# A change to a kernel

A Trainium2 kernel in raw Bass. Each change is traced through the code before it is run; then its result is given, and at the end why.

## The inputs

The reference program's inputs, by name, type and shape:

~~~text
x: float32 [3125, 256]
src: int32 [50000]
dst: int32 [50000]
edge_type_8: int32 [50000]
edge_weight: float32 [50000]
L0_gnn_weight: float32 [8, 8192]
L0_ffn_gamma: float32 [256]
L0_ffn_beta: float32 [256]
L0_ffn_Wr: float32 [256, 8]
L0_ffn_br: float32 [8]
L0_ffn_W1: float32 [8, 256, 512]
L0_ffn_b1: float32 [8, 512]
L0_ffn_W2: float32 [8, 512, 256]
L0_ffn_b2: float32 [8, 256]
~~~

## The kernel

This version passes the check below. Parts that the changes do not touch are left out, as marked.

~~~python
from contextlib import ExitStack
import numpy as np
import concourse.bass as bass
from concourse import mybir
F32 = mybir.dt.float32
F32R = mybir.dt.float32r
I32 = mybir.dt.int32
U32 = mybir.dt.uint32
ALU = mybir.AluOpType
ACT = mybir.ActivationFunctionType
AX = mybir.AxisListType
P = 128
N, D = 3125, 256
E = 50000
R = 8
NB = 8
SB = D // NB
X, H = 8, 512
DC, HC = D // P, H // P
EPS = 1e-5
TN = 125
NT = N // TN
GT = 3
NG = NT // GT
SLOT = P
# ... lines 26 to 31 stand in the diff
LEAST = (4, 3, 3)
ECP = EC + QC * max(LEAST)
RING = 4
LAG = 2
THIRD = 21846
NEVER = 4096
FAR = 1.0e4
# ... lines 39 to 43 left out
assert all(a <= b for a, b in zip(PIECES, LEAST)) and ECP <= EB * P and len(PARTS) % 2 == 0
assert NT * TN == N and NG * GT + 1 == NT and sorted(ORDER) == list(range(NT))
def build_program(nc, x, src, dst, rel, norm, gnn_w, gamma, beta, wr, br, w1, b1, w2, b2,
                  starts_f, starts_i, least, out):
    y = nc.dram_tensor("y_rows", [N * R, D], F32).ap()
    y_nodes = y.rearrange("(n r) d -> n (r d)", r=R)
    top = ExitStack()
    with top:
        def sb(stack, name, shape, dt=F32):
            return stack.enter_context(nc.sbuf_tensor(name, shape, dt))
        def sem(name):
            return top.enter_context(nc.semaphore(name))
        bank = [top.enter_context(nc.psum_tensor(f"bank{i}", [P, 512], F32)) for i in range(8)]
        row_t = sb(top, "row_t", [P, ECP], I32)
        dst_t = sb(top, "dst_t", [P, ECP])
        norm_t = sb(top, "norm_t", [P, ECP])
        ident = sb(top, "ident", [P, P])
        iota = sb(top, "iota", [P, TN])
        starts = sb(top, "starts", [P, NT])
        starts_r = sb(top, "starts_r", [1, 32], I32)
        span_lo = sb(top, "span_lo", [1, 32], I32)
        span_n = sb(top, "span_n", [1, 32], I32)
        gam = sb(top, "gam", [P, DC])
        bet = sb(top, "bet", [P, DC])
        wr_s = sb(top, "wr_s", [P, DC, X])
        br_s = sb(top, "br_s", [P, X])
        b1_s = sb(top, "b1_s", [P, X, HC])
        b2_s = sb(top, "b2_s", [X, D])
        iota8 = sb(top, "iota8", [P, X])
        zero_r = sb(top, "zero_r", [P, TN + 1], F32R)
        mv = sb(top, "mv", [P, FULL + 1, 2])
# ... lines 75 to 83 stand in the diff
        with ExitStack() as early:
            xall = sb(early, "xall", [P, FULL + 1, D])
            stat_x = sb(early, "stat_x", [P, FULL + 1, 6])
            xnorm = sb(early, "xnorm", [P, 2, D])
            wbh = sb(early, "wbh", [P, DC, R, P], F32R)
# ... lines 89 to 95 stand in the diff
            e_rel = sb(early, "e_rel", [P, EB, P], I32)
            e_norm = sb(early, "e_norm", [P, EB, P])
            rowf = sb(early, "rowf", [P, EB, P])
            dstf = sb(early, "dstf", [P, EB, P])
            diag = sb(early, "diag", [P, 2, P])
            iota_t = sb(early, "iota_t", [NT, EC])
            hit = sb(early, "hit", [NT, EC])
            hit2 = sb(early, "hit2", [NT, EC])
            ones = sb(early, "ones", [P, NT])
            mnmx = sb(early, "mnmx", [P, 2, EB])
            ends = sb(early, "ends", [NT, 2])
            least_s = sb(early, "least_s", [NT, 1])
            lohi = sb(early, "lohi", [NT, 4])
            lohi_i = sb(early, "lohi_i", [NT, 2], I32)
        w1h = sb(top, "w1h", [P, DC, X, H], F32R)
        w1l = sb(top, "w1l", [P, DC, X, H], F32R)
        w2h = sb(top, "w2h", [P, HC, X, D], F32R)
        w2l = sb(top, "w2l", [P, HC, X, D], F32R)
        gath = sb(top, "gath", [P, QC * RING, D])
        idx = sb(top, "idx", [P, QC * RING], I32)
        m_s = sb(top, "m_s", [P, 2 * QC, TN])
        iota_s = sb(top, "iota_s", [P, TN])
        xtf = sb(top, "xtf", [P, DC, COLS])
        xth = sb(top, "xth", [P, 2, DC, COLS], F32R)
        xtl = sb(top, "xtl", [P, 2, DC, COLS], F32R)
# ... lines 121 to 126 left out
        ixf = sb(top, "ixf", [P, GT, X])
        dlt = sb(top, "dlt", [P, GT])
        tnh = sb(top, "tnh", [P, GT])
        w12 = sb(top, "w12", [P, 2, GT])
# ... lines 131 to 141 stand in the diff
        diag_rdy = sem("diag_rdy")
        pe_edge = sem("pe_edge")
        span_col = sem("span_col")
        span_rdy = sem("span_rdy")
# ... lines 146 to 148 left out
        wb_h = sem("wb_h")
        wb_l = sem("wb_l")
        xp_t = sem("xp_t")
        xp_h = sem("xp_h")
        xp_l = sem("xp_l")
# ... lines 154 to 162 stand in the diff
        landed = sem("landed")
        m_used = sem("m_used")
        m_rdy = sem("m_rdy")
        iota_rdy = sem("iota_rdy")
# ... lines 167 to 185 left out
        bank_y, bank_tp = bank[0:4], bank[4:6]
        bank_h, bank_o, bank_acc, bank_t = bank[0:3], bank[3:6], bank[6], bank[7]
        gnn_v = gnn_w.rearrange("r (b i o) -> b i r o", b=NB, i=SB)
        w1_v = w1.rearrange("e (c p) h -> e p c h", p=P)
        w2_v = w2.rearrange("e (c p) d -> e p c d", p=P)
        n_small = 10
        full_rows = E // P
        rest_e = E - full_rows * P
        eb_full = full_rows // P
        eb_rest = full_rows - eb_full * P
        def part_of(engine, g, k, part, parts):
# ... lines 197 to 253 stand in the diff
                    start = sp.value_load(starts_r[0:1, bass.ds(g * GT + k, 1)], min_val=0, max_val=N - TN)
                    sp.dma_start(out[bass.ds(start, TN), :], x1[0:TN, par, k, :]).then_inc(st_out[k], 16)
            def load_group(g, tiles):
                sp.wait_ge(t_made, g * 4 - 2)
# ... lines 258 to 260 left out
            with sp.Fori(0, (NG - 2) // 2) as i:
# ... lines 262 to 268 left out
            sp.wait_ge(st_out[0], 16 * (NG + 2))
            for k in range(1, GT):
                sp.wait_ge(st_out[k], 16 * (NG + 1))
        @block.gpsimd
        def _(pool):
            pool.memset(ident[:, :], 0.0).then_inc(pool_const, 1)
            pool.wait_ge(pool_const, 1)
            pool.affine_select(out=ident[:, :], in_=ident[:, :], compare_op=ALU.not_equal, fill=1.0,
                               base=0, pattern=[[-1, P]], channel_multiplier=1).then_inc(pool_const, 1)
            pool.iota(iota[:, :], pattern=[[1, TN]], base=0, channel_multiplier=0,
                      allow_small_or_imprecise_dtypes=True).then_inc(pool_const, 1)
            pool.iota(iota8[:, :], pattern=[[1, X]], base=0, channel_multiplier=0,
# ... lines 281 to 286 stand in the diff
            with pool.Fori(0, NT) as i:
                n = pool.value_load(span_n[0:1, bass.ds(i, 1)], min_val=min(LEAST), max_val=NEVER)
                pool.reg_add(total, total, n)
            pool.reg_alu(total, total, RING.bit_length() - 1, ALU.logical_shift_right)
            turns = pool.snap(total, min_val=NT * min(LEAST) // RING, max_val=NEVER * NT)
            col = pool.alloc_register("col")
            left = pool.alloc_register("left")
            at = pool.alloc_register("at")
# ... lines 295 to 302 stand in the diff
                c = pool.snap(col, min_val=0, max_val=ECP - QC)
                own = slice(QC * j, QC * j + QC)
                pool.tensor_copy(idx[:, own], row_t[:, bass.ds(c, QC)]).then_inc(idx_rdy, 1)
                pool.reg_add(col, col, QC)
                pool.reg_sub(left, left, 1)
                with pool.If_eq(left, 0):
                    pool.reg_add(at, at, 1)
                    a = pool.snap(at, min_val=0, max_val=NT)
                    pool.reg_load(col, span_lo[0:1, bass.ds(a, 1)])
                    pool.reg_load(left, span_n[0:1, bass.ds(a, 1)])
                pool.wait_ge(idx_rdy, turn * RING + j + 1)
                if not first:
                    pool.wait_ge(land[(j - LAG) % RING], (turn + (1 if j >= LAG else 0)) * (16 * QC))
                pool.sem_inc(landed, 1)
                for s in range(QC * j, QC * j + QC):
# ... lines 318 to 326 left out
            for j in range(LAG):
                pool.wait_ge(land[RING - LAG + j], turns * (16 * QC))
                pool.sem_inc(landed, 1)
            for j in range(RING):
                pool.wait_ge(land[j], turns * (16 * QC))
        @block.tensor
        def _(pe):
            def split_mm(outp, stat_h, stat_l, mov_h, mov_l, start, stop):
                pe.matmul(outp, stat_h, mov_h, start=start, stop=False)
                pe.matmul(outp, stat_h, mov_l, start=False, stop=False)
                return pe.matmul(outp, stat_l, mov_h, start=False, stop=stop)
            pe.sem_inc(y2_mm, GT)
            pe.sem_inc(m_used, QC + 1)
            pe.wait_ge(pool_const, 2)
            pe.wait_ge(edge_f, 3)
            for b, t in enumerate((rowf, dstf, e_norm)):
                for k in range(EB):
                    last = pe.transpose(bank[b][:, k * P:(k + 1) * P], t[:, k, :], ident[:, :])
# ... lines 345 to 359 stand in the diff
                                        xnorm[:, par, c * P:(c + 1) * P], ident[:, :])
                last.then_inc(xp_t, 1)
            def mul_y(t, par):
# ... lines 363 to 392 stand in the diff
            def sum_part(g, k, part, parts, m_set):
                if part == 0:
                    if not (isinstance(g, int) and g == 0 and k == 0):
                        pe.wait_ge(x1_rdy, g * GT + k)
# ... lines 397 to 399 left out
                with pe.Fori(0, n):
                    b = pe.snap(batch, min_val=0, max_val=NEVER * NT)
# ... lines 402 to 404 left out
                    for j in range(QC):
                        pe.wait_ge(m_rdy, b * QC + j + 1)
                        pe.matmul(bank_acc[0:TN, 0:D], m_s[:, m_set * QC + j, :],
                                  gath[:, bass.ds(s * QC + j, 1), :].rearrange("p a d -> p (a d)"),
# ... lines 409 to 417 left out
            def turn_over(g, first, tiles):
                pe.wait_ge(z_rdy, g + 1)
                t_free(g, first // 2)
                for k in range(first, min(first + 2, tiles)):
                    for c in range(DC):
                        at = (k - first) * D + c * P
                        last = pe.transpose(bank_t[:, at:at + TN], xz[0:TN, k, c * P:(c + 1) * P], ident[0:TN, 0:TN])
                last.then_inc(t_made, 1)
            def route(g, tiles):
# ... lines 427 to 429 left out
                for k in range(tiles):
                    for c in range(DC):
                        last = pe.matmul(bank_t[0:TN, k * X:(k + 1) * X], xtf[:, c, k * SLOT:k * SLOT + TN],
                                         wr_s[:, c, :], start=(c == 0), stop=(c == DC - 1))
                last.then_inc(t_made, 1)
            def turn_weights(g, tiles):
                t_free(g, (tiles + 1) // 2 + 1)
                pe.wait_ge(wf_rdy, g + 1)
                for k in range(tiles):
                    last = pe.transpose(bank_t[0:X, k * SLOT:k * SLOT + TN], wfull[0:TN, k, :], ident[0:TN, 0:TN])
                last.then_inc(t_made, 1)
# ... lines 441 to 446 left out
            def up(g, par, e, tiles):
# ... lines 448 to 450 left out
                for hc in range(HC):
                    back = 2 if e == 0 and hc < 2 else 3
                    if not (isinstance(g, int) and g * X * HC + e * HC + hc < back):
                        pe.wait_ge(h_act, g * (X * HC) + (e * HC + hc + 1 - back))
                    for c in range(DC):
                        f = slice(hc * P, (hc + 1) * P)
                        last = split_mm(bank_h[(e + hc) % 3][:, 0:cols], w1h[:, c, e, f], w1l[:, c, e, f],
                                        xth[:, par, c, 0:cols], xtl[:, par, c, 0:cols], c == 0, c == DC - 1)
                    last.then_inc(h_mm, 1)
            def down(g, e, tiles):
                pe.wait_ge(h_split, g * (X * HC) + e * HC + HC)
                for k in range(tiles):
# ... lines 463 to 469 left out
                    for hc in range(HC):
                        f = slice(k * SLOT, k * SLOT + TN)
                        last = split_mm(bank_o[k][0:TN, 0:D], hh[:, e % 2, hc, f], hl[:, e % 2, hc, f],
                                        w2h[:, hc, e, :], w2l[:, hc, e, :], hc == 0, hc == HC - 1)
                    last.then_inc(y2_mm, 1)
            def experts(g, par, tiles, ahead):
                for e in range(X):
                    for place in ("up", "down"):
# ... lines 478 to 490 left out
                                up(g + 1, 1 - par, 0, ahead)
                        else:
                            if e == 0:
                                turn_weights(g, tiles)
# ... lines 495 to 500 stand in the diff
            turn_over(0, 0, GT)
            turn_over(0, 2, GT)
            route(0, GT)
            pe.wait_ge(w_l, 2 * X)
            up(0, 0, 0, GT)
            with pe.Fori(0, (NG - 2) // 2) as i:
# ... lines 507 to 512 left out
        def _(act):
            act.dma_start(starts_r[:, 0:NT], starts_i).then_inc(ld_small, 16)
            act.dma_start(starts[:, :], starts_f.partition_broadcast(P)).then_inc(ld_small, 16)
            act.wait_ge(fill, 1)
            for b in range(NB):
                c, q = b * SB // P, b * SB % P
                act.dma_start(wraw[q:q + SB, c, :, q:q + SB], gnn_v[b]).then_inc(ld_wb, 16)
            act.dma_start(ends[:, 0:1], starts_f.rearrange("(n a) -> n a", a=1)).then_inc(ld_small, 16)
            act.dma_start(least_s[:, :], least.rearrange("(n a) -> n a", a=1)).then_inc(ld_small, 16)
            with nc.allow_non_contiguous_dma(reason="small parameters, once"):
                act.dma_start(gam[:, :], gamma.rearrange("(c p) -> p c", p=P)).then_inc(ld_small, 16)
                act.dma_start(bet[:, :], beta.rearrange("(c p) -> p c", p=P)).then_inc(ld_small, 16)
                act.dma_start(b1_s[:, :, :].rearrange("p e c -> p (e c)"),
                              b1.rearrange("e (c p) -> p (e c)", p=P)).then_inc(ld_small, 16)
            act.dma_start(wr_s[:, :, :], wr.rearrange("(c p) e -> p c e", p=P)).then_inc(ld_small, 16)
            act.dma_start(br_s[:, :], br.partition_broadcast(P)).then_inc(ld_small, 16)
# ... lines 529 to 573 stand in the diff
                    act.wait_ge(st_out[k], g * 16)
                act.activation(x1[0:TN, par, k, :], bank_acc[0:TN, 0:D], ACT.Copy).then_inc(x1_rdy, 1)
            def gelu(g, e, tiles):
                cols = tiles * SLOT
                if not (isinstance(g, int) and g == 0 and e < 2):
                    act.wait_ge(y2_mm, g * (GT * X) + ((e - 1) * tiles + GT if e else 0))
                for hc in range(HC):
                    act.wait_ge(h_mm, g * (X * HC) + e * HC + hc + 1)
# ... lines 582 to 588 left out
            def experts(g, par, tiles, ahead):
                for e in range(X):
# ... lines 591 to 594 left out
                        gelu(g + 1, 0, ahead)
                    for place in ("up", "down"):
                        k, part = PARTS.get((e, place), (GT, 0))
# ... lines 598 to 606 stand in the diff
                for par in range(2):
                    experts(i * 2 + par, par, GT, GT)
            experts(NG - 2, 0, GT, GT)
# ... lines 610 to 612 left out
        def _(dve):
            seq = dve.alloc_register("dve_steps")
            dve.reg_mov(seq, 0)
            def chain(*steps):
                for step in steps:
                    step().then_inc(dve_seq, 1)
                    dve.reg_add(seq, seq, 1)
                    dve.wait_ge(dve_seq, dve.snap(seq, min_val=0, max_val=1 << 20))
                    dve.sem_inc(dve_go, 1)
            def rsqrt_steps(rows, n):
# ... lines 623 to 634 left out
            def each(tiles, f):
                def step():
                    for k in range(tiles):
                        last = f(k)
                    return last
                return step
            def statistics(rows, tiles, source, stat, a=1.0, b=EPS):
                chain(
                    each(tiles, lambda k: dve.bn_stats(stat[0:rows, k, :], source(k))),
                    each(tiles, lambda k: dve.bn_aggr(mv[0:rows, k, :], stat[0:rows, k, :])),
                    lambda: dve.tensor_scalar(ve[0:rows, 0:tiles], mv[0:rows, 0:tiles, 1], a, b, ALU.mult,
                                              ALU.add),
                    *rsqrt_steps(rows, tiles),
                )
# ... lines 649 to 651 left out
            dve.sem_inc(y2_add, GT)
            dve.memset(wraw[:, :, :, :], 0.0).then_inc(fill, 1)
# ... lines 654 to 657 left out
            dve.memset(e_norm[:, EB - 1, :], 0.0).then_inc(fill, 1)
            dve.memset(ones[:, :], 1.0)
            dve.memset(zero_r[:, :].bitcast(F32), 0.0)
            dve.memset(span_lo[:, :], 0)
            dve.memset(span_n[:, :], NEVER)
            dve.wait_ge(ld_edge, 16 * 12)
            dve.tensor_copy(rowf[:, :, :], e_src[:, :, :])
            dve.tensor_copy(dstf[:, :, :], e_dst[:, :, :]).then_inc(edge_f, 1)
            dve.wait_ge(edge_f, 1)
            dve.tensor_reduce(mnmx[:, 0, :], dstf[:, :, :], AX.X, ALU.min)
            dve.tensor_reduce(mnmx[:, 1, :], dstf[:, :, :], AX.X, ALU.max).then_inc(edge_f, 1)
            dve.scalar_tensor_tensor(out=rowf[:, :, :], in0=rowf[:, :, :], scalar=float(R), in1=e_rel[:, :, :],
                                     op0=ALU.mult, op1=ALU.add).then_inc(edge_f, 1)
            dve.wait_ge(edge_f, 3)
            dve.wait_ge(pool_const, 5)
            for i in range(2 * EB):
                if i >= 2:
# ... lines 675 to 713 stand in the diff
                                  mv[:, at, 0], rs[:, at], ALU.subtract, ALU.mult).then_inc(xhat_rdy, 1)
            def low_part(t, par):
# ... lines 716 to 758 stand in the diff
            dve.reg_mov(batch, 0)
            def match_batch(m_set, again):
                b = dve.snap(batch, min_val=0, max_val=NEVER * NT)
                c = dve.snap(ecol, min_val=0, max_val=ECP - QC)
                if not again:
                    dve.wait_ge(m_used, b * QC + 1)
                for j in range(QC):
                    if again:
                        dve.wait_ge(m_used, b * QC + (j + 2))
                    dve.tensor_scalar(m_s[:, m_set * QC + j, :], iota_s[:, :], dst_t[:, bass.ds(c + j, 1)],
                                      norm_t[:, bass.ds(c + j, 1)], ALU.is_equal, ALU.mult).then_inc(m_rdy, 1)
                dve.reg_add(batch, batch, 1)
                dve.reg_add(ecol, ecol, QC)
            def match_first(g, k, part, m_set):
                if part == 0:
                    dve.reg_load(ecol, span_lo[0:1, bass.ds(g * GT + k, 1)])
                    if not (isinstance(g, int) and g * GT + k == 0):
                        dve.wait_ge(m_rdy, dve.snap(batch, min_val=1, max_val=NEVER * NT) * QC)
                    dve.tensor_scalar(iota_s[:, :], iota[:, :], starts[:, bass.ds(g * GT + k, 1)], None,
                                      ALU.add).then_inc(iota_rdy, 1)
                    dve.wait_ge(iota_rdy, g * GT + k + 1)
                    dve.sem_inc(dve_go, 1)
                match_batch(m_set, False)
            def match_rest(g, k, part, parts, m_set):
                dve.reg_mov(left, part_of(dve, g, k, part, parts))
                with dve.If_ne(left, 1):
                    with dve.Fori(1, dve.snap(left, min_val=2, max_val=NEVER)):
                        match_batch(m_set, True)
                    dve.sem_inc(dve_go, 1)
# ... lines 788 to 792 left out
            def activations(g, par, first, tiles):
                last_k = min(first + 2, tiles)
                dve.wait_ge(t_made, g * 4 + first // 2 + 1)
                for k in range(first, last_k):
                    for c in range(DC):
                        at = (k - first) * D + c * P
                        last = dve.tensor_scalar(xtf[:, c, k * SLOT:k * SLOT + TN], bank_t[:, at:at + TN],
                                                 gam[:, c:c + 1], bet[:, c:c + 1], ALU.mult, ALU.add)
                last.then_inc(t_read, 1)
                dve.wait_ge(t_read, g * 4 + first // 2 + 1)
                for k in range(first, last_k):
                    f = slice(k * SLOT, k * SLOT + TN)
                    last = dve.tensor_copy(xth[:, par, :, f], xtf[:, :, f])
                chain(lambda: last)
                for k in range(first, last_k):
                    f = slice(k * SLOT, k * SLOT + TN)
                    dve.tensor_tensor(xtl[:, par, :, f], xtf[:, :, f], xth[:, par, :, f], ALU.subtract).then_inc(xt_rdy, 1)
            def rank(g, tiles):
                use = (tiles + 1) // 2
                dve.wait_ge(t_made, g * 4 + use + 1)
                for k in range(tiles):
                    last = dve.tensor_tensor(logit[0:TN, k, :], bank_t[0:TN, k * X:(k + 1) * X], br_s[0:TN, :], ALU.add)
                last.then_inc(t_read, 1)
                dve.wait_ge(t_read, g * 4 + use + 1)
                dve.sem_inc(dve_go, 1)
# ... lines 818 to 821 left out
                dve.tensor_tensor(dlt[0:TN, 0:tiles], mx8[0:TN, 0:tiles, 0], mx8[0:TN, 0:tiles, 1],
                                  ALU.subtract).then_inc(dlt_rdy, 1)
                dve.tensor_copy(ixf[0:TN, 0:tiles, :], ix8[0:TN, 0:tiles, :])
            def weigh(g, tiles):
# ... lines 826 to 838 left out
                dve.tensor_tensor(wfull[0:TN, 0:tiles, :], wfull[0:TN, 0:tiles, :], logit[0:TN, 0:tiles, :],
                                  ALU.add).then_inc(wf_rdy, 1)
            def take_weights(g, tiles):
                use = (tiles + 1) // 2 + 1
                dve.wait_ge(t_made, g * 4 + use + 1)
                for k in range(tiles):
                    last = dve.tensor_copy(wft[:, k * SLOT:k * SLOT + TN], bank_t[0:X, k * SLOT:k * SLOT + TN])
                last.then_inc(wft_rdy, 1)
                dve.wait_ge(wft_rdy, g + 1)
                dve.sem_inc(t_read, 1)
            def add_bias2(g, par, tiles):
                for k in range(tiles):
                    dve.wait_ge(b_mm, g * GT + k + 1)
                    dve.wait_ge(y2_add, g * (GT * X) + GT + k + 1)
                    dve.tensor_tensor(x1[0:TN, par, k, :], bank_o[k][0:TN, 0:D], x1[0:TN, par, k, :],
                                      ALU.add).then_inc(b_add, 1)
            def low_parts(g, e, tiles):
                cols = tiles * SLOT
                for hc in range(HC):
                    dve.wait_ge(h_act, g * (X * HC) + e * HC + hc + 1)
                    dve.tensor_tensor(hl[:, e % 2, hc, 0:cols], hidden[:, e % 2, hc, 0:cols],
                                      hh[:, e % 2, hc, 0:cols], ALU.subtract).then_inc(h_split, 1)
            def add(g, par, e, tiles):
                for k in range(tiles):
# ... lines 863 to 867 left out
                    dve.scalar_tensor_tensor(out=x1[0:TN, par, k, :], in0=bank_o[k][0:TN, 0:D],
                                             scalar=wfull[0:TN, k, e:e + 1], in1=x1[0:TN, par, k, :],
                                             op0=ALU.mult, op1=ALU.add).then_inc(y2_add, 1)
# ... lines 871 to 874 left out
            def experts(g, par, tiles, ahead, ahead2):
# ... lines 876 to 881 left out
                for e in range(X):
# ... lines 883 to 901 left out
                        activations(g + 1, 1 - par, 2, ahead)
                    if e == X - 1 and ahead2:
                        begin_part(g + 2, 0, ahead2)
# ... lines 905 to 912 stand in the diff
            activations(0, 0, 0, GT)
            activations(0, 0, 2, GT)
            rank(0, GT)
# ... lines 916 to 918 left out
            with dve.Fori(0, (NG - 2) // 2) as i:
# ... lines 920 to 924 left out
def kernel(x, src, dst, edge_type_8, edge_weight, L0_gnn_weight, L0_ffn_gamma, L0_ffn_beta, L0_ffn_Wr, L0_ffn_br,
# ... lines 926 to 944 left out
~~~

## The check

Each version is built for the chip and then run in the instruction-level simulator with its race detector on. The run must end, and the outputs must be finite and agree with the reference within bounds. A version can fail by a data race, a semaphore race, a deadlock, NaN or inf, wrong values, a read of memory that it has not written, or a refusal by the build. The simulator fills memory that was never written with NaN and refuses most reads of bytes that still belong to an earlier tile.

## Change 1, to the kernel above

~~~diff
--- before.py
+++ after.py
@@ -26,6 +26,9 @@
 COLS = GT * SLOT
 FULL = N // P
 REST = N - FULL * P
+YB = 4
+HALVES = 2 * X
+STAGES = 6
 EC = (E + P - 1) // P
 EB = (EC + P - 1) // P
 QC = 4
@@ -75,9 +78,9 @@
         rs = sb(top, "rs", [P, FULL + 1])
         rt = sb(top, "rt", [P, FULL + 1])
         ve = sb(top, "ve", [P, FULL + 1])
+        with ExitStack() as staging:
+            w_stage = sb(staging, "w_stage", [P, STAGES, DC * H])
         hh = sb(top, "hh", [P, 2, HC, COLS], F32R)
-        with ExitStack() as staging:
-            w_stage = sb(staging, "w_stage", [P, 2, DC * H])
         with ExitStack() as staging:
             hidden = sb(staging, "hidden", [P, 2, HC, COLS])
         hl = sb(top, "hl", [P, 2, HC, COLS], F32R)
@@ -89,7 +92,7 @@
             wbl = sb(early, "wbl", [P, DC, R, P], F32R)
             xph = sb(early, "xph", [P, 2, DC, P], F32R)
             xpl = sb(early, "xpl", [P, 2, DC, P], F32R)
-            ybuf = sb(early, "ybuf", [P, 2, R, DC, P])
+            ybuf = sb(early, "ybuf", [P, YB, R, DC, P])
             wraw = sb(early, "wraw", [P, DC, R, P])
             e_src = sb(early, "e_src", [P, EB, P], I32)
             e_dst = sb(early, "e_dst", [P, EB, P], I32)
@@ -131,11 +134,10 @@
         wfull = sb(top, "wfull", [P, GT, X])
         wft = xtf[0:X, :, :].rearrange("p c n -> p (c n)")
         ld_edge = sem("ld_edge")
-        ld_x = sem("ld_x")
+        ld_x = [sem(f"ld_x{i}") for i in range(5)]
         ld_wb = sem("ld_wb")
         ld_small = sem("ld_small")
-        ld_w1 = sem("ld_w1")
-        ld_w2 = sem("ld_w2")
+        ld_w = [sem(f"ld_w{i}") for i in range(STAGES)]
         pool_const = sem("pool_const")
         fill = sem("fill")
         edge_f = sem("edge_f")
@@ -154,9 +156,10 @@
         y_mm = sem("y_mm")
         y_ev_a = sem("y_ev_a")
         y_ev_v = sem("y_ev_v")
-        y_st = [sem(f"y_st{i}") for i in range(2)]
+        y_st = [sem(f"y_st{i}") for i in range(YB)]
         w_h = sem("w_h")
         w_l = sem("w_l")
+        table_rdy = sem("table_rdy")
         early_done = sem("early_done")
         idx_rdy = sem("idx_rdy")
         land = [sem(f"land{i}") for i in range(RING)]
@@ -197,57 +200,64 @@
             n = engine.value_load(span_n[0:1, bass.ds(g * GT + k, 1)], min_val=min(LEAST), max_val=NEVER)
             return n if parts == 1 else (n + part) // 4 if parts == 4 else ((n + part) * THIRD) // (1 << 16)
         block = top.enter_context(nc.Block())
+        def y_stored(engine):
+            for i in range(YB):
+                engine.wait_ge(y_st[i], 16 * (FULL // YB) + (32 if i == FULL % YB else 0))
+        def half(h):
+            e, stage = h // 2, w_stage[:, h % STAGES, :]
+            if h % 2 == 0:
+                return w1_v[e], stage.rearrange("p (c h) -> p c h", c=DC), w1h[:, :, e, :], w1l[:, :, e, :]
+            return w2_v[e], stage.rearrange("p (c d) -> p c d", c=HC), w2h[:, :, e, :], w2l[:, :, e, :]
         @block.sync
         def _(sp):
-            sp.sem_inc(y_st[1], 16)
             for k in range(GT):
                 sp.sem_inc(st_out[k], 16)
+            arrays = ((src, e_src), (dst, e_dst), (rel, e_rel), (norm, e_norm))
+            rows = [a[0:full_rows * P].rearrange("(t p) -> t p", p=P) for a, _ in arrays]
+            for r, (a, t) in zip(rows, arrays):
+                sp.dma_start(t[:, 0:eb_full, :],
+                             r[0:eb_full * P].rearrange("(b t) p -> t b p", t=P)).then_inc(ld_edge, 16)
             sp.wait_ge(fill, 2)
-            for a, t in ((src, e_src), (dst, e_dst), (rel, e_rel), (norm, e_norm)):
-                rows = a[0:full_rows * P].rearrange("(t p) -> t p", p=P)
-                sp.dma_start(t[:, 0:eb_full, :],
-                             rows[0:eb_full * P].rearrange("(b t) p -> t b p", t=P)).then_inc(ld_edge, 16)
-                sp.dma_start(t[0:eb_rest, eb_full, :], rows[eb_full * P:full_rows]).then_inc(ld_edge, 16)
+            for r, (a, t) in zip(rows, arrays):
+                sp.dma_start(t[0:eb_rest, eb_full, :], r[eb_full * P:full_rows]).then_inc(ld_edge, 16)
                 sp.dma_start(t[eb_rest:eb_rest + 1, eb_full, 0:rest_e],
                              a[full_rows * P:E].rearrange("(a n) -> a n", a=1)).then_inc(ld_edge, 16)
             q = FULL // 4
             for c in range(4):
                 sp.dma_start(xall[:, c * q:(c + 1) * q, :],
-                             x[c * q * P:(c + 1) * q * P, :].rearrange("(t p) d -> p t d", p=P)).then_inc(ld_x, 16)
-            sp.dma_start(xall[0:REST, FULL, :], x[FULL * P:N, :]).then_inc(ld_x, 16)
-            for e in range(2):
-                (sp.dma_start(w_stage[:, 0, :].rearrange("p (c h) -> p c h", c=DC), w1_v[0]).then_inc(ld_w1, 16)
-                 if e == 0 else
-                 sp.dma_start(w_stage[:, 1, :].rearrange("p (c d) -> p c d", c=HC), w2_v[0]).then_inc(ld_w2, 16))
-            def store_y(t, i, par):
+                             x[c * q * P:(c + 1) * q * P, :].rearrange("(t p) d -> p t d", p=P)).then_inc(ld_x[c], 16)
+            sp.dma_start(xall[0:REST, FULL, :], x[FULL * P:N, :]).then_inc(ld_x[4], 16)
+            def store_y(t, j):
                 sp.wait_ge(y_ev_a, t * 2 + 2)
                 sp.wait_ge(y_ev_v, t * 2 + 2)
                 sp.dma_start(y_nodes[bass.ds(t * P, P), :],
-                             ybuf[:, par, :, :, :].rearrange("p r c g -> p (r c g)")).then_inc(y_st[par], 16)
-            with sp.Fori(0, FULL // 2) as i:
-                store_y(i * 2, i, 0)
-                store_y(i * 2 + 1, i, 1)
+                             ybuf[:, j, :, :, :].rearrange("p r c g -> p (r c g)")).then_inc(y_st[j], 16)
+            def load_half(h):
+                there, stage, _, _ = half(h)
+                sp.dma_start(stage, there).then_inc(ld_w[h % STAGES], 16)
+            for t in range(YB):
+                store_y(t, t)
+            for h in range(STAGES):
+                load_half(h)
+            with sp.Fori(1, FULL // YB) as i:
+                for j in range(YB):
+                    store_y(i * YB + j, j)
             sp.wait_ge(y_ev_a, FULL * 2 + 2)
             sp.wait_ge(y_ev_v, FULL * 2 + 2)
-            yb = ybuf[:, FULL % 2, :, :, :].rearrange("p r c g -> p (r c g)")
+            yb = ybuf[:, FULL % YB, :, :, :].rearrange("p r c g -> p (r c g)")
             k = REST // 16 * 16
-            sp.dma_start(y_nodes[FULL * P:FULL * P + k, :], yb[0:k, :]).then_inc(y_st[FULL % 2], 16)
-            sp.dma_start(y_nodes[FULL * P + k:N, :], yb[k:REST, :]).then_inc(y_st[FULL % 2], 16)
+            sp.dma_start(y_nodes[FULL * P:FULL * P + k, :], yb[0:k, :]).then_inc(y_st[FULL % YB], 16)
+            sp.dma_start(y_nodes[FULL * P + k:N, :], yb[k:REST, :]).then_inc(y_st[FULL % YB], 16)
             def load_xin(g, k):
                 start = sp.value_load(starts_r[0:1, bass.ds(g * GT + k, 1)], min_val=0, max_val=N - TN)
                 sp.dma_start(xz[0:TN, k, :], x[bass.ds(start, TN), :]).then_inc(ld_xin[k], 16)
-            sp.wait_ge(y_st[0], 16 * (FULL // 2) + 32)
-            sp.wait_ge(y_st[1], 16 + 16 * (FULL // 2))
+            y_stored(sp)
             sp.wait_ge(ld_small, 16 * n_small)
             for k in range(GT):
                 load_xin(0, k)
-            with sp.Fori(1, X) as e:
-                sp.wait_ge(w_l, e * 2 - 1)
-                sp.dma_start(w_stage[:, 0, :].rearrange("p (c h) -> p c h", c=DC),
-                             w1_v[bass.ds(e, 1)].rearrange("a p c h -> p (a c) h")).then_inc(ld_w1, 16)
-                sp.wait_ge(w_l, e * 2)
-                sp.dma_start(w_stage[:, 1, :].rearrange("p (c d) -> p c d", c=HC),
-                             w2_v[bass.ds(e, 1)].rearrange("a p c d -> p (a c) d")).then_inc(ld_w2, 16)
+            for h in range(STAGES, HALVES):
+                sp.wait_ge(w_l, h - STAGES + 1)
+                load_half(h)
             def store_out(g, par, tiles):
                 for k in range(tiles):
                     sp.wait_ge(y2_add, GT + g * (GT * X) + (X - 1) * tiles + k + 1)
@@ -281,6 +291,9 @@
                       allow_small_or_imprecise_dtypes=True).then_inc(pool_const, 1)
             pool.iota(iota_t[:, :], pattern=[[1, EC]], base=0, channel_multiplier=0,
                       allow_small_or_imprecise_dtypes=True).then_inc(pool_const, 1)
+            pool.wait_ge(wb_h, 1)
+            pool.tensor_tensor(wbl[:, :, :, :], wraw[:, :, :, :], wbh[:, :, :, :], ALU.subtract).then_inc(wb_l, 1)
+            pool.wait_ge(table_rdy, 1)
             pool.wait_ge(span_rdy, 1)
             total = pool.alloc_register("total")
             pool.reg_mov(total, RING - 1)
@@ -295,8 +308,7 @@
             pool.reg_mov(at, 0)
             pool.reg_load(col, span_lo[0:1, 0:1])
             pool.reg_load(left, span_n[0:1, 0:1])
-            pool.wait_ge(y_st[0], 16 * (FULL // 2) + 32)
-            pool.wait_ge(y_st[1], 16 + 16 * (FULL // 2))
+            y_stored(pool)
             def gather_batch(turn, j, first=False):
                 if not (isinstance(turn, int) and turn == 0):
                     pool.wait_ge(m_used, (turn * RING + (j + 2 - RING)) * QC + 1)
@@ -345,15 +357,11 @@
                 last.then_inc(pe_edge, 1)
             for i in range(2 * EB):
                 pe.wait_ge(diag_rdy, i + 1)
-                pe.matmul(bank[3 + i // EB][0:NT, (i % EB) * P:(i % EB + 1) * P], ones[:, :],
+                pe.matmul(bank[6 + i // EB][0:NT, (i % EB) * P:(i % EB + 1) * P], ones[:, :],
                           diag[:, i % 2, :], start=True, stop=True).then_inc(pe_edge, 1)
-            pe.wait_ge(span_col, 1)
-            for i in range(2):
-                last = pe.transpose(bank[6][0:1, i * 32:i * 32 + NT], lohi[:, 2 + i:3 + i], ident[0:NT, 0:NT])
-            last.then_inc(pe_edge, 1)
-            def make_y(t, par, first_two=False):
+            def make_y(t, par):
                 pe.wait_ge(xhat_rdy, t + 1)
-                if not first_two:
+                if not (isinstance(t, int) and t < 2):
                     pe.wait_ge(xp_l, t - 1)
                 for c in range(DC):
                     last = pe.transpose(bank_tp[par][:, c * P:(c + 1) * P],
@@ -363,30 +371,30 @@
                 pe.wait_ge(xp_l, t + 1)
                 for u in range(4):
                     c, half = u // 2, u % 2
-                    pe.wait_ge(y_ev_a if half == 0 else y_ev_v, t * 2 + c - 1)
+                    if not (isinstance(t, int) and t == 0):
+                        pe.wait_ge(y_ev_v if half else y_ev_a, t * 2 + c - 1)
                     split_mm(bank_y[u][:, :], xph[:, par, c, :], xpl[:, par, c, :],
                              wbh[:, c, 4 * half:4 * half + 4, :].rearrange("p r g -> p (r g)"),
                              wbl[:, c, 4 * half:4 * half + 4, :].rearrange("p r g -> p (r g)"),
                              True, True).then_inc(y_mm, 1)
+            def tile_y(t, j):
+                if not (isinstance(t, int) and t == FULL):
+                    make_y(t + 1, (j + 1) % 2)
+                mul_y(t, j % 2)
+            make_y(0, 0)
             pe.wait_ge(wb_l, 1)
-            pe.wait_ge(span_rdy, 1)
-            make_y(0, 0, True)
-            make_y(1, 1, True)
-            pe.wait_ge(xp_l, 1)
-            for u in range(4):
-                c, half = u // 2, u % 2
-                split_mm(bank_y[u][:, :], xph[:, 0, c, :], xpl[:, 0, c, :],
-                         wbh[:, c, 4 * half:4 * half + 4, :].rearrange("p r g -> p (r g)"),
-                         wbl[:, c, 4 * half:4 * half + 4, :].rearrange("p r g -> p (r g)"),
-                         True, True).then_inc(y_mm, 1)
-            with pe.Fori(0, FULL // 2 - 1) as i:
-                make_y(i * 2 + 2, 0)
-                mul_y(i * 2 + 1, 1)
-                make_y(i * 2 + 3, 1)
-                mul_y(i * 2 + 2, 0)
-            make_y(FULL, 0)
-            mul_y(FULL - 1, 1)
-            mul_y(FULL, 0)
+            pe.wait_ge(table_rdy, 1)
+            for t in range(YB):
+                tile_y(t, t)
+            with pe.Fori(1, FULL // YB - 1) as i:
+                for j in range(YB):
+                    tile_y(i * YB + j, j)
+            for t in range(FULL - YB, FULL + 1):
+                tile_y(t, t % YB)
+            pe.wait_ge(span_col, 1)
+            for i in range(2):
+                last = pe.transpose(bank[6][0:1, i * 32:i * 32 + NT], lohi[:, 2 + i:3 + i], ident[0:NT, 0:NT])
+            last.then_inc(pe_edge, 1)
             batch = pe.alloc_register("pe_batch")
             slot = pe.alloc_register("pe_slot")
             pe.reg_mov(batch, 0)
@@ -495,6 +503,7 @@
                             if e == X - 2 and ahead > 2:
                                 turn_over(g + 1, 2, ahead)
                             down(g, e, tiles)
+            pe.wait_ge(span_rdy, 1)
             pe.wait_ge(early_done, 1)
             for k in range(GT):
                 sum_part(0, k, 0, 1, (GT - k) % 2)
@@ -529,45 +538,41 @@
             act.dma_start(b2_s[:, :], b2).then_inc(ld_small, 16)
             act.wait_ge(ld_wb, 16 * NB)
             act.activation(wbh[:, :, :, :], wraw[:, :, :, :], ACT.Copy).then_inc(wb_h, 1)
+            act.wait_ge(pe_edge, 3)
+            act.activation(row_t[:, 0:ECP], bank[0][:, 0:ECP], ACT.Copy)
+            act.activation(dst_t[:, 0:ECP], bank[1][:, 0:ECP], ACT.Copy)
+            act.activation(norm_t[:, 0:ECP], bank[2][:, 0:ECP], ACT.Copy).then_inc(table_rdy, 1)
             def part_of_y(t, par):
                 act.wait_ge(xp_t, t + 1)
                 act.activation(xph[:, par, :, :].rearrange("p c n -> p (c n)"), bank_tp[par][:, 0:D],
                                ACT.Copy).then_inc(xp_h, 1)
-            def copy_y(t, par, u):
+            def copy_y(t, j, u):
                 act.wait_ge(y_mm, t * 4 + u + 1)
-                act.activation(ybuf[:, par, 0:4, u // 2, :], bank_y[u][:, :].rearrange("p (r g) -> p r g", g=P),
+                act.activation(ybuf[:, j, 0:4, u // 2, :], bank_y[u][:, :].rearrange("p (r g) -> p r g", g=P),
                                ACT.Copy).then_inc(y_ev_a, 1)
+            def tile_y(i, j):
+                t = i * YB + j
+                if not (isinstance(t, int) and t == FULL):
+                    if not (isinstance(t, int) and t == 0):
+                        act.wait_ge(y_mm, t * 4)
+                    part_of_y(t + 1, (j + 1) % 2)
+                if not (isinstance(t, int) and t < YB):
+                    act.wait_ge(y_st[j], i * 16)
+                copy_y(t, j, 0)
+                copy_y(t, j, 2)
             part_of_y(0, 0)
-            part_of_y(1, 1)
-            copy_y(0, 0, 0)
-            copy_y(0, 0, 2)
-            with act.Fori(0, FULL // 2 - 1) as i:
-                for par, t in ((0, i * 2 + 2), (1, i * 2 + 3)):
-                    act.wait_ge(y_mm, t * 4 - 4)
-                    part_of_y(t, par)
-                    if par == 1:
-                        act.wait_ge(y_st[0], i * 16 + 16)
-                        copy_y(t - 1, 0, 0)
-                        copy_y(t - 1, 0, 2)
-                    else:
-                        act.wait_ge(y_st[1], 16 + i * 16)
-                        copy_y(t - 1, 1, 0)
-                        copy_y(t - 1, 1, 2)
-            act.wait_ge(y_mm, FULL * 4 - 4)
-            part_of_y(FULL, 0)
-            act.wait_ge(y_st[1], 16 + (FULL // 2 - 1) * 16)
-            copy_y(FULL - 1, 1, 0)
-            copy_y(FULL - 1, 1, 2)
-            act.wait_ge(y_st[0], (FULL // 2) * 16)
-            copy_y(FULL, 0, 0)
-            copy_y(FULL, 0, 2)
-            for e in range(X):
-                act.wait_ge(ld_w1, 16 * (e + 1))
-                act.activation(w1h[:, :, e, :], w_stage[:, 0, :].rearrange("p (c h) -> p c h", c=DC),
-                               ACT.Copy).then_inc(w_h, 1)
-                act.wait_ge(ld_w2, 16 * (e + 1))
-                act.activation(w2h[:, :, e, :], w_stage[:, 1, :].rearrange("p (c d) -> p c d", c=HC),
-                               ACT.Copy).then_inc(w_h, 1)
+            for t in range(YB):
+                tile_y(0, t)
+            with act.Fori(1, FULL // YB - 1) as i:
+                for j in range(YB):
+                    tile_y(i, j)
+            for t in range(FULL - YB, FULL + 1):
+                tile_y(t // YB, t % YB)
+            y_stored(act)
+            def high_part(h):
+                _, stage, high, _ = half(h)
+                act.wait_ge(ld_w[h % STAGES], 16 * (h // STAGES + 1))
+                act.activation(high, stage, ACT.Copy).then_inc(w_h, 1)
             def take_x1(g, par, k):
                 act.wait_ge(acc_rdy, g * GT + k + 1)
                 if not (isinstance(g, int) and g < 2):
@@ -598,9 +603,14 @@
                         if k < ahead and part == PIECES[k] - 1:
                             take_x1(g + 1, 1 - par, k)
             act.wait_ge(ld_small, 16 * n_small)
+            for h in range(HALVES):
+                high_part(h)
+                if h == 2 * STAGES - 1:
+                    take_x1(0, 0, 0)
+            take_x1(0, 0, 1)
+            take_x1(0, 0, 2)
             act.wait_ge(early_done, 1)
-            for k in range(GT):
-                take_x1(0, 0, k)
+            act.wait_ge(w_l, HALVES)
             tanh_of_gap(0, GT)
             gelu(0, 0, GT)
             with act.Fori(0, (NG - 2) // 2) as i:
@@ -675,39 +685,39 @@
                     dve.wait_ge(pe_edge, 3 + i - 1)
                 dve.tensor_scalar(diag[:, i % 2, :], ident[:, :], mnmx[:, i // EB, i % EB:i % EB + 1], None,
                                   ALU.mult).then_inc(diag_rdy, 1)
-            dve.wait_ge(pe_edge, 3)
-            dve.tensor_copy(row_t[:, 0:ECP], bank[0][:, 0:ECP])
-            dve.tensor_copy(dst_t[:, 0:ECP], bank[1][:, 0:ECP])
-            dve.tensor_copy(norm_t[:, 0:ECP], bank[2][:, 0:ECP])
-            dve.wait_ge(pe_edge, 3 + 2 * EB)
-            dve.wait_ge(ld_small, 16 * n_small)
-            chain(
-                lambda: dve.tensor_scalar(ends[:, 1:2], ends[:, 0:1], float(TN), None, ALU.add),
-                lambda: dve.tensor_scalar(hit[:, :], bank[4][0:NT, 0:EC], ends[:, 0:1], None, ALU.is_ge),
-                lambda: dve.scalar_tensor_tensor(out=hit[:, :], in0=bank[3][0:NT, 0:EC], scalar=ends[:, 1:2],
-                                                 in1=hit[:, :], op0=ALU.is_lt, op1=ALU.mult),
-                lambda: dve.scalar_tensor_tensor(out=hit2[:, :], in0=iota_t[:, :], scalar=1.0, in1=hit[:, :],
-                                                 op0=ALU.add, op1=ALU.mult),
-                lambda: dve.tensor_reduce(lohi[:, 1:2], hit2[:, :], AX.X, ALU.max),
-                lambda: dve.scalar_tensor_tensor(out=hit2[:, :], in0=hit[:, :], scalar=-FAR, in1=iota_t[:, :],
-                                                 op0=ALU.mult, op1=ALU.add),
-                lambda: dve.tensor_reduce(lohi[:, 0:1], hit2[:, :], AX.X, ALU.min),
-                lambda: dve.tensor_scalar(lohi[:, 2:3], lohi[:, 0:1], FAR, float(EC - 1), ALU.add, ALU.min),
-                lambda: dve.scalar_tensor_tensor(out=lohi[:, 3:4], in0=lohi[:, 1:2], scalar=QC - 1.0, in1=lohi[:, 2:3],
-                                                 op0=ALU.add, op1=ALU.subtract),
-                lambda: dve.tensor_scalar(lohi_i[:, 0:1], lohi[:, 3:4], least_s[:, 0:1], None, ALU.max),
-                lambda: dve.tensor_scalar(lohi_i[:, 1:2], lohi_i[:, 0:1], 2, None, ALU.arith_shift_right),
-            )
-            dve.tensor_copy(lohi[:, 3:4], lohi_i[:, 1:2]).then_inc(span_col, 1)
-            dve.wait_ge(pe_edge, 4 + 2 * EB)
-            dve.tensor_copy(span_lo[:, 0:NT], bank[6][0:1, 0:NT])
-            dve.tensor_copy(span_n[:, 0:NT], bank[6][0:1, 32:32 + NT]).then_inc(span_rdy, 1)
-            dve.wait_ge(wb_h, 1)
-            dve.tensor_tensor(wbl[:, :, :, :], wraw[:, :, :, :], wbh[:, :, :, :], ALU.subtract).then_inc(wb_l, 1)
-            dve.wait_ge(ld_x, 16 * 5)
-            statistics(P, FULL + 1, lambda k: xall[:, k, :], stat_x)
-            def normalise_x(t, par, wait=True):
-                if wait:
+            def make_spans():
+                dve.wait_ge(pe_edge, 3 + 2 * EB)
+                dve.wait_ge(ld_small, 16 * n_small)
+                chain(
+                    lambda: dve.tensor_scalar(ends[:, 1:2], ends[:, 0:1], float(TN), None, ALU.add),
+                    lambda: dve.tensor_scalar(hit[:, :], bank[7][0:NT, 0:EC], ends[:, 0:1], None, ALU.is_ge),
+                    lambda: dve.scalar_tensor_tensor(out=hit[:, :], in0=bank[6][0:NT, 0:EC], scalar=ends[:, 1:2],
+                                                     in1=hit[:, :], op0=ALU.is_lt, op1=ALU.mult),
+                    lambda: dve.scalar_tensor_tensor(out=hit2[:, :], in0=iota_t[:, :], scalar=1.0, in1=hit[:, :],
+                                                     op0=ALU.add, op1=ALU.mult),
+                    lambda: dve.tensor_reduce(lohi[:, 1:2], hit2[:, :], AX.X, ALU.max),
+                    lambda: dve.scalar_tensor_tensor(out=hit2[:, :], in0=hit[:, :], scalar=-FAR, in1=iota_t[:, :],
+                                                     op0=ALU.mult, op1=ALU.add),
+                    lambda: dve.tensor_reduce(lohi[:, 0:1], hit2[:, :], AX.X, ALU.min),
+                    lambda: dve.tensor_scalar(lohi[:, 2:3], lohi[:, 0:1], FAR, float(EC - 1), ALU.add, ALU.min),
+                    lambda: dve.scalar_tensor_tensor(out=lohi[:, 3:4], in0=lohi[:, 1:2], scalar=QC - 1.0, in1=lohi[:, 2:3],
+                                                     op0=ALU.add, op1=ALU.subtract),
+                    lambda: dve.tensor_scalar(lohi_i[:, 0:1], lohi[:, 3:4], least_s[:, 0:1], None, ALU.max),
+                    lambda: dve.tensor_scalar(lohi_i[:, 1:2], lohi_i[:, 0:1], 2, None, ALU.arith_shift_right),
+                )
+                dve.tensor_copy(lohi[:, 3:4], lohi_i[:, 1:2]).then_inc(span_col, 1)
+                dve.wait_ge(pe_edge, 4 + 2 * EB)
+                dve.tensor_copy(span_lo[:, 0:NT], bank[6][0:1, 0:NT])
+                dve.tensor_copy(span_n[:, 0:NT], bank[6][0:1, 32:32 + NT]).then_inc(span_rdy, 1)
+                dve.wait_ge(span_rdy, 1)
+                dve.wait_ge(table_rdy, 1)
+            def loaded_x(k):
+                if k % (FULL // 4) == 0:
+                    dve.wait_ge(ld_x[k // (FULL // 4)], 16)
+                return xall[:, k, :]
+            statistics(P, FULL + 1, loaded_x, stat_x)
+            def normalise_x(t, par):
+                if not (isinstance(t, int) and t < 2):
                     dve.wait_ge(xp_t, t - 1)
                 at = bass.ds(t, 1)
                 dve.tensor_scalar(xnorm[:, par, :], xall[:, at, :].rearrange("p a d -> p (a d)"),
@@ -716,43 +726,38 @@
                 dve.wait_ge(xp_h, t + 1)
                 dve.tensor_tensor(xpl[:, par, :, :].rearrange("p c n -> p (c n)"), bank_tp[par][:, 0:D],
                                   xph[:, par, :, :].rearrange("p c n -> p (c n)"), ALU.subtract).then_inc(xp_l, 1)
-            def copy_y(t, par, u):
+            def copy_y(t, j, u):
                 dve.wait_ge(y_mm, t * 4 + u + 1)
-                dve.tensor_copy(ybuf[:, par, 4:8, u // 2, :],
+                dve.tensor_copy(ybuf[:, j, 4:8, u // 2, :],
                                 bank_y[u][:, :].rearrange("p (r g) -> p r g", g=P)).then_inc(y_ev_v, 1)
-            normalise_x(0, 0, False)
-            normalise_x(1, 1, False)
+            def tile_y(i, j):
+                t = i * YB + j
+                if not (isinstance(t, int) and t + 2 > FULL):
+                    normalise_x(t + 2, j % 2)
+                if not (isinstance(t, int) and t + 1 > FULL):
+                    low_part(t + 1, (j + 1) % 2)
+                if not (isinstance(i, int) and i == 0):
+                    dve.wait_ge(y_st[j], i * 16)
+                copy_y(t, j, 1)
+                copy_y(t, j, 3)
+            normalise_x(0, 0)
+            normalise_x(1, 1)
             low_part(0, 0)
-            normalise_x(2, 0)
-            low_part(1, 1)
-            copy_y(0, 0, 1)
-            copy_y(0, 0, 3)
-            with dve.Fori(0, FULL // 2 - 1) as i:
-                for par in range(2):
-                    t = i * 2 + 2 + par
-                    normalise_x(t + 1, 1 - par)
-                    low_part(t, par)
-                    dve.wait_ge(y_st[1 - par], i * 16 + 16)
-                    copy_y(t - 1, 1 - par, 1)
-                    copy_y(t - 1, 1 - par, 3)
-            low_part(FULL, 0)
-            dve.wait_ge(y_st[1], 16 + (FULL // 2 - 1) * 16)
-            copy_y(FULL - 1, 1, 1)
-            copy_y(FULL - 1, 1, 3)
-            dve.wait_ge(y_st[0], (FULL // 2) * 16)
-            copy_y(FULL, 0, 1)
-            copy_y(FULL, 0, 3)
-            dve.wait_ge(y_st[0], 16 * (FULL // 2) + 32)
-            dve.wait_ge(y_st[1], 16 + 16 * (FULL // 2))
-            dve.memset(xth[:, :, :].bitcast(F32), 0.0)
-            dve.memset(xtl[:, :, :].bitcast(F32), 0.0).then_inc(early_done, 1)
-            for e in range(X):
-                dve.wait_ge(w_h, 2 * e + 1)
-                dve.tensor_tensor(w1l[:, :, e, :], w_stage[:, 0, :].rearrange("p (c h) -> p c h", c=DC),
-                                  w1h[:, :, e, :], ALU.subtract).then_inc(w_l, 1)
-                dve.wait_ge(w_h, 2 * e + 2)
-                dve.tensor_tensor(w2l[:, :, e, :], w_stage[:, 1, :].rearrange("p (c d) -> p c d", c=HC),
-                                  w2h[:, :, e, :], ALU.subtract).then_inc(w_l, 1)
+            for j in range(YB):
+                tile_y(0, j)
+            with dve.Fori(1, FULL // YB - 1) as i:
+                for j in range(YB):
+                    tile_y(i, j)
+            for t in range(FULL - YB, FULL + 1):
+                tile_y(t // YB, t % YB)
+            make_spans()
+            y_stored(dve)
+            dve.memset(xth[:, :, :, :].bitcast(F32), 0.0)
+            dve.memset(xtl[:, :, :, :].bitcast(F32), 0.0).then_inc(early_done, 1)
+            def low_part_of_half(h):
+                _, stage, high, low = half(h)
+                dve.wait_ge(w_h, h + 1)
+                dve.tensor_tensor(low, stage, high, ALU.subtract).then_inc(w_l, 1)
             batch = dve.alloc_register("dve_batch")
             ecol = dve.alloc_register("dve_col")
             left = dve.alloc_register("dve_left")
@@ -905,8 +910,11 @@
                     add(g, par, e, tiles)
                 if ahead:
                     weigh(g + 1, ahead)
+            splits = ((0, 2 * STAGES), (2 * STAGES, HALVES), (HALVES, HALVES))
             for k in range(GT):
                 match_first(0, k, 0, (GT - k) % 2)
+                for h in range(*splits[k]):
+                    low_part_of_half(h)
                 match_rest(0, k, 0, 1, (GT - k) % 2)
             both_statistics(0, 0, GT)
             normalise(0, 0, GT)
~~~

### Trace

1. Hunks in order.
 - Constants: YB=4, HALVES=16, STAGES=6.
 - `w_stage` goes from 2 to 6 stages and is allocated before `hh`; `ybuf` goes from 2 to 4 slots.
 - Semaphores: `ld_x` becomes five, `ld_w` six, `y_st` four; `table_rdy` is new.
 - SP: edge loads partly move ahead of `fill`; stores rotate over four slots; weight loads become 16 halves.
 - Pool: takes the `wbl` subtraction; new waits.
 - PE: min/max matmuls move to banks 6 and 7; the y loop is rewritten; the span transposes move after it.
 - ACT: copies `row_t`, `dst_t`, `norm_t`; y loop and weight splitting rewritten; `take_x1(0,0,k)` is interleaved.
 - DVE: spans become `make_spans` after the y loop; `loaded_x`, the y loop and `low_part_of_half` are new.

2. Space and aliasing. `w_stage` is 6*1024*4 = 24576 B. Its stack closes before `hh` (2*4*384*4 = 12288 B), then `hidden`, then `hl` at the address of `hidden` (12288 B). Stages 0–2 therefore lie on `hh` and 3–5 on `hidden`/`hl`, ending exactly where `early` begins. Early bytes: `xall` 25600, `stat_x` 600, `xnorm` 2048, `wbh` 8192, `wbl` 8192, `xph`+`xpl` 4096, `ybuf` 32768, `wraw` 8192, six edge arrays 12288, `diag` 1024, three EC rows 4692, and about 170 more. The sum is about 107.9 kB, below the 131072 B of w1h..w2l that cover it. The peak does not grow, and `gath`, `m_s` and `x1` are not reached by `early`.

3. Edge and x loads. eb_full = 390//128 = 3, so the early loads fill blocks 0..2. The printed memset `e_norm[:, EB - 1, :]` covers block 3 only; its three siblings are in left-out lines. The block-3 loads still follow `sp.wait_ge(fill, 2)`. `ld_edge` still totals 12*16. `loaded_x` waits at k = 0, 6, 12, 18, 24 on `ld_x[0..4]`, each with one DMA, and precedes each `bn_stats`. The memset of the unloaded rows of tile 24 would be in left-out lines and is not altered.

4. Table copies on ACT. Banks 0..2 are written by the transposes; `act.wait_ge(pe_edge, 3)` covers all three. ECP = 391+16 = 407 columns of 512 written. ScalarE may read PSUM; the outputs are SBUF. Row numbers reach at most 24999, exact in fp32, so the cast into I32 keeps them. Could PE overwrite banks 0..2 early? `pe.wait_ge(table_rdy, 1)` stands before the first `mul_y`. `make_y(0, 0)` before it writes bank 4 only. Readers: Pool waits `table_rdy` before `row_t`; DVE does so at the end of `make_spans` before `dst_t` and `norm_t`.

5. `wbl` on Pool. All operands are SBUF, so the engine may access them. `wb_h` follows ACT's `ld_wb` wait, so `wraw` is complete. PE waits `wb_l` before use. Pool's next read of `span_n` follows `span_rdy`. No cycle: Pool needs only ACT for `wb_h` and `table_rdy`, and for `table_rdy` ACT needs `pe_edge` 3, which needs DVE's `edge_f` and Pool's constants, issued earlier.

6. Y loop, sets. PE runs t = 0..3, then i = 1..4 (t = 4..19), then 20..24; ACT and DVE the same. SP stores 0..3, i = 1..5 (to 23), then tile 24 from slot 0.
 - First trip: DVE normalises 0, 1, does `low_part(0, 0)`, which needs ACT's `part_of_y(0, 0)` and PE's `make_y(0, 0)`; both run ahead of it. `normalise_x(2)` waits `xp_t` ≥ 1. PE `tile_y(0)` transposes tile 1 and multiplies tile 0; DVE `low_part(1)` gets `xp_h` 2.
 - Middle, t = 9: PE `make_y(10)` needs `xhat_rdy` 11 and `xp_l` 9, from DVE's trip 8 and trip 7. `mul_y(9)` needs `xp_l` 10 (trip 8) and `y_ev` 17 then 18, the copies of tile 8, which need only `y_mm` 36. ACT waits `y_mm` ≥ 36 before `xph` of tile 10 overwrites tile 8's; `xpl` follows through `xp_h`.
 - Last: DVE skips normalise for t = 23, 24 and the low part for 24; ACT skips its part at 24; PE skips `make_y` at 24. Tile 24 waits `y_st[0]` ≥ 96, six stores (0,4,...,20).

7. Is the `y_st` wait ambiguous? For slot j at trip i the value i*16 needs all earlier stores of that slot, and the next store waits `y_ev_a` and `y_ev_v` of copies that sit behind this wait. `y_stored` needs 96+32 for slot 0 and 96 for the rest, every DMA counted in full, as the Trainium skill's page on DMA asks (only the full count means landed). It closes.

8. Spans late. Banks 6 and 7 are written by `matmul(bank[6 + i // EB]...)` and untouched by the y loop, which uses 0..5. DVE waits `pe_edge` 11 and `ld_small`, reads one PSUM operand per instruction, then raises `span_col`. PE has by then left the y loop; its transposes into bank 6 come after `span_col`, and `pe_edge` 12 releases the copies. `bank_acc` (6) and `bank_t` (7) are used after `pe.wait_ge(span_rdy, 1)`. No pair of engines meets in one bank.

9. Does ACT overwrite early data that `make_spans` still reads? `y_stored(act)` does not wait for the spans. ACT writes `w1h` (offset 0–32768: `xall`, `stat_x`, `xnorm`, part of `wbh`) and `w2h` (65536–98304: end of `ybuf`, `wraw`, the four `e_` arrays, start of `rowf`). `iota_t`, `hit`, `ends`, `lohi` begin past 103000, under `w2l`. Only DVE writes `w2l`, after `make_spans` and its `pe_edge` wait. `rowf` and `e_norm` were last read by PE before `pe_edge` 3. `wraw` was last read before `wb_l`, upstream of every y store. The riskiest alias is therefore closed by the offsets, by some 4.7 kB.

10. Weight halves. Load h ≥ 6 waits `w_l` ≥ h-5, so half h-6 is split; the DVE split followed `w_h`, ACT's own read. ACT waits `ld_w[h % 6]` at 16, 32, 48; the next DMA on that semaphore cannot issue before that wait passed. Views match: 2*512 and 4*256 are both 1024.

11. Deadlock in the interleave. DVE: first match of tile 0 passes, as `m_used` starts at 5; then low halves 0..11, needing `w_h` 12. ACT gives these with loads 6..11 needing `w_l` 1..6. ACT then waits in `take_x1(0,0,0)` for `acc_rdy` 1; DVE's `match_rest` comes after half 11 and needs nothing more of ACT. PE finishes tile 0, ACT raises `x1_rdy`, then does halves 12..15; DVE's low 12..15 sit after `match_first(0,1)`, whose `m_used` comes from tile 0's matmuls. Loads 12..15 need `w_l` 7..10. `match_rest(0,1)` follows, and `take_x1(0,0,1)` is behind `w_h` 16. The third tile has an empty range. No cycle. SP's x loads before them wait only for `y_stored` and `ld_small`.

12. First write of `hh` and `hidden` over the stages: `gelu(0, 0, GT)` follows `act.wait_ge(w_l, HALVES)`, so all 16 splits have read them. `hl` is written after `h_act`. PE waits `w_l` 16 before `up`. The removed `early_done` wait before `take_x1` is covered, since `acc_rdy` follows PE's own `early_done` wait.

13. Local name `half` inside `mul_y` shadows the helper only there. `xth[:, :, :, :]` covers the same bytes. Semaphores grow by about eleven.

14. Nothing failed. The riskiest new access is the early ACT write of `w2h` beside `make_spans`, closed by the layout and by `y_stored(act)`; the remaining doubt is the I32 output on ACT and the float32r output on Pool, where the Trainium skill states no ban. The forecast is a pass.

Verdict before the run: it passes the check (chance of passing: 82 in 100).

### Result

The version passed the check.

## Why change 1 passed

A near version failed with a data race:

~~~text
RaceCondition: Single-core race (core 0)
READ(span_lo) without proper synchronization with prior op WRITE(span_lo) which is DVE instruction #198, but this READ is only synchronized with DVE instructions through #197.
Prior Instruction I-8832 : DVE TensorCopy wait:S[pe_edge]>=12 out=[dt.int32@span_lo_set:[[32, 1], [1, 25]]] in=[dt.float32@bank6_set:[[512, 1], [1, 25]]] 
Current Instruction I-8841 : DVE TensorLoad out=[R[DVE_dve_col]] in=[dt.int32@span_lo_set:[[32, 1], [1, 1]]] 
~~~

From that version to this one:

~~~diff
--- before.py
+++ after.py
@@ -294,4 +294,5 @@
             pool.wait_ge(wb_h, 1)
             pool.tensor_tensor(wbl[:, :, :, :], wraw[:, :, :, :], wbh[:, :, :, :], ALU.subtract).then_inc(wb_l, 1)
+            pool.wait_ge(table_rdy, 1)
             pool.wait_ge(span_rdy, 1)
             total = pool.alloc_register("total")
@@ -503,4 +504,5 @@
                                 turn_over(g + 1, 2, ahead)
                             down(g, e, tiles)
+            pe.wait_ge(span_rdy, 1)
             pe.wait_ge(early_done, 1)
             for k in range(GT):
@@ -708,4 +710,6 @@
                 dve.tensor_copy(span_lo[:, 0:NT], bank[6][0:1, 0:NT])
                 dve.tensor_copy(span_n[:, 0:NT], bank[6][0:1, 32:32 + NT]).then_inc(span_rdy, 1)
+                dve.wait_ge(span_rdy, 1)
+                dve.wait_ge(table_rdy, 1)
             def loaded_x(k):
                 if k % (FULL // 4) == 0:
~~~

The place most easily broken is DVE's read of its own result. `make_spans` now ends just before the edge phase. `dve.reg_load(ecol, span_lo[0:1, ...])` in `match_first` reads what `dve.tensor_copy(span_lo[:, 0:NT], bank[6][0:1, 0:NT])` wrote. The near version lacked `dve.wait_ge(span_rdy, 1)`. Its message names this pair: write I-8832, DVE instruction #198, and TensorLoad I-8841, synchronized with DVE only through #197. The added wait closes it: `span_rdy` rises when the `span_n` copy, issued after the `span_lo` copy, completes.

The rule comes from the message: a read needs a wait or an explicit drain that covers the write, on one engine too. The Trainium skill's VectorE page agrees, since it says the DRAIN does not make a same-engine read-after-write safe.

The kernel before the change had the same copy and load. There `pe.wait_ge(span_rdy, 1)` stood before `make_y(0, 0, True)`, and DVE later waited on `xp_t`, which PE raised after it, so the copies were ordered. With the spans moved behind the y loop that path is gone.

The added `dve.wait_ge(table_rdy, 1)` orders ACT's `dst_t` and `norm_t` copies before DVE reads them. What its absence alone gives was not run.

The trace in hindsight. One phrase of step 6 is too narrow: the copies of tile 8 need more than `y_mm` 36, because ACT and DVE both wait for `y_st[0]` at 32 before them. Step 7 closes that wait, so the conclusion stands. The pass rests on steps 4 to 12, but none names the pair that the near version broke. Step 8 cites PE's `span_rdy` wait for banks 6 and 7, and step 4 the `table_rdy` wait; DVE's `reg_load` of `span_lo` and its own `span_rdy` wait are never tested. Recounted: early's sizes sum to 107860 B, the gap in step 9 is about 103000 - 98304, some 4700 B, and eleven semaphores are added. Step 3's sibling memsets, step 2's claim on `x1` and step 12's `acc_rdy` increment rest on left-out lines. The doubt over ACT's I32 and Pool's float32r outputs is settled for the build and the simulator; the chip was not run.

To carry over. When a block whose result the same engine later loads into a register is moved later, find which wait used to cover its last writes, and check that a wait on their completion still precedes the load.
